# A change to a kernel

A Trainium2 kernel in Tile. Each change is traced through the code before it is run; then its result is given, and at the end why.

## The inputs

From the reference program:

~~~python
kernel_name = 'mk_gnn_resnorm_d1_gnn_r8_b42399'
_drawn_inputs = setup_inputs
def setup_inputs(seed: int=0):
    np.random.seed(seed)
    _w = jnp.asarray
    def _rec_inputs():
        import jax
        import jax.numpy as jnp
        _gk = jax.random.key(seed)
        x = -0.000202 + 1 * jax.random.normal(jax.random.fold_in(_gk, 1), (12500, 128), jnp.float32)
        _s = jax.random.randint(jax.random.fold_in(_gk, 2), (200000,), 0, 12500, jnp.int32)
        _d = jax.random.randint(jax.random.fold_in(_gk, 3), (200000,), 0, 12500, jnp.int32)
        _loop = jnp.arange(12500, dtype=jnp.int32)
        src = jnp.concatenate([_s, _d, _loop])
        dst = jnp.concatenate([_d, _s, _loop])
        _o = jnp.argsort(dst, stable=True)
        src = src[_o]
        dst = dst[_o]
        return (x, src, dst)
    x, src, dst = _rec_inputs()
    def _L0_gnn_setup():
        import jax, jax.numpy as jnp
        import numpy as np
        N_NODES = 6250
        N_EDGES = 100000
        IN_FEAT = 128
        OUT_FEAT = 128
        key = jax.random.key(seed)
        ks = jax.random.split(key, 9)
        s = 1.0 / np.sqrt(IN_FEAT)
        return {'x': jax.random.normal(ks[0], (N_NODES, IN_FEAT), dtype=jnp.float32), 'src': jax.random.randint(ks[1], (N_EDGES,), 0, N_NODES), 'dst': jax.random.randint(ks[2], (N_EDGES,), 0, N_NODES), 'W1': jax.random.uniform(ks[3], (IN_FEAT, OUT_FEAT), jnp.float32, -s, s), 'b1': jax.random.uniform(ks[4], (OUT_FEAT,), jnp.float32, -s, s), 'W2': jax.random.uniform(ks[5], (OUT_FEAT, 1), jnp.float32, -s, s), 'b2': jax.random.uniform(ks[6], (1,), jnp.float32, -s, s), 'W4': jax.random.uniform(ks[7], (IN_FEAT, OUT_FEAT), jnp.float32, -s, s), 'b4': jax.random.uniform(ks[8], (OUT_FEAT,), jnp.float32, -s, s)}
    _L0_gnn_all = _L0_gnn_setup()
    _L0_gnn_in = {k: v for k, v in _L0_gnn_all.items() if k in ('W1', 'b1', 'W2', 'b2', 'W4', 'b4')}
    del _L0_gnn_all
    return {'x': x, 'src': src, 'dst': dst, 'L0_gnn_W1': _L0_gnn_in['W1'], 'L0_gnn_b1': _L0_gnn_in['b1'], 'L0_gnn_W2': _L0_gnn_in['W2'], 'L0_gnn_b2': _L0_gnn_in['b2'], 'L0_gnn_W4': _L0_gnn_in['W4'], 'L0_gnn_b4': _L0_gnn_in['b4']}
def setup_inputs(seed=0):
    import zlib
    import numpy as np
    out = dict(_drawn_inputs(seed))
    spreads = {}
    factors = {'L0_gnn_b1': 26.638}
    for name, (base, spread) in spreads.items():
        noise = np.random.default_rng([zlib.crc32(name.encode()), seed]).standard_normal(out[name].shape)
        drawn = base * np.exp(spread * noise) if base else spread * noise
        out[name] = jnp.asarray(drawn.astype(out[name].dtype))
    for name, factor in factors.items():
        out[name] = (out[name] * factor).astype(out[name].dtype)
    return out
~~~

## The kernel

This version passes the check below. Parts that the changes do not touch are left out, as marked.

~~~python
from contextlib import ExitStack, contextmanager
import concourse.bass as bass
import concourse.tile as tile
from concourse import mybir
from concourse.bass import IndirectOffsetOnAxis, ds
from concourse.masks import make_identity
from concourse._compat import with_exitstack
F32 = mybir.dt.float32
BF16 = mybir.dt.bfloat16
F16 = mybir.dt.float16
I32 = mybir.dt.int32
U16 = mybir.dt.uint16
AF = mybir.ActivationFunctionType
OP = mybir.AluOpType
# ... lines 15 to 17 left out
P = 128
D = 128
K = 8
J = K // 2
KV = 4
BE = K * P
SUB = 2
# ... lines 25 to 28 left out
G = 4
# ... lines 30 to 32 left out
NW = 4
AHEAD = 4
LB = 5
NH = 8
NX = NH // 2
FIRST = P // K
MORE = 10
PLAIN = FIRST + MORE
# ... lines 41 to 45 left out
RG = 4
HK = HR * HS
HQ = HK // P
# ... lines 49 to 51 left out
BP = J * P
RW = BP + HK
NO = 2
NY = 3
W0 = 4
LAST = 121
LISTS = 2
S2 = P // LISTS
CE = 1402
HL = CE // LISTS
WL = HL + 1
BL = BE // LISTS
BPL = BL // 2
HE = HS // LISTS
# ... lines 66 to 87 left out
):
    nc = tc.nc
    N = x.shape[0]
    E = src.shape[0]
    E1 = PLAIN * BE
    NS = PLAIN - (E1 - E) // CE
    NF = PLAIN + (E - E1) // CE
    TAIL = E - E1 - (NF - PLAIN) * CE
    NK = NS // SUB
# ... lines 97 to 100 left out
    assert NS == NF + 1 and NS % SUB == 0 and TAIL <= BL and SUB == 2
    chunks = [(n0, P, TC) for n0 in range(0, N - P * TC + 1, P * TC)]
    n0 = len(chunks) * P * TC
    while n0 < N:
        t = max(1, (N - n0) // P)
        p_ = min(P, (N - n0) // t)
        chunks.append((n0, p_, t))
        n0 += p_ * t
    const = ctx.enter_context(tc.tile_pool(name="const", bufs=1))
# ... lines 110 to 112 left out
    ep = ctx.enter_context(tc.tile_pool(name="edges", bufs=1))
    pp = ctx.enter_context(tc.tile_pool(name="placed", bufs=2))
    sets = [(s0, min(S2, NS - s0), min(S2, NF - s0)) for s0 in range(PLAIN, NS, S2)]
    placed = {0: (const.tile([P, K, PLAIN], I32, name="src0"),
                  const.tile([P, K, PLAIN], BF16, name="rel0"),
                  const.tile([P, K, PLAIN], BF16, name="off0"))}
# ... lines 119 to 121 left out
    def load_first(edges, s0, m):
        t = early(P, I32)[:m * K]
# ... lines 124 to 126 left out
    def load(i):
# ... lines 128 to 144 left out
        with nc.allow_non_contiguous_dma(reason="each block's and each part's first dst"):
            for h in range(LISTS):
                at = slice(h * S2, h * S2 + n)
# ... lines 148 to 152 left out
    of_buf = const.tile([P, HT * RG * HB * HS], F32, name="of")
# ... lines 154 to 163 left out
    base_r = early(NS, I32)[0:1, :]
# ... lines 165 to 178 left out
    load_bases(PLAIN, NS)
    wni = const.tile([P, 2, D], F32, name="wni")
    wneg = wni[:, 0, :]
    ident = wni[:, 1, :]
    make_identity(nc, ident)
    away_i = const.tile([P, P], F32, name="away_i")
    nc.vector.tensor_scalar_mul(away_i, ident, -1.0)
    rows = {}
    for name, v in (("w2_r", W2), ("b4_r", b4)):
# ... lines 188 to 190 left out
    b4_r, w2_r = rows["b4_r"], rows["w2_r"]
# ... lines 192 to 215 left out
    for i, t in enumerate(terms):
        at = slice(i * HALF // 2, i * HALF // 2 + 1)
# ... lines 218 to 228 left out
    gate = fix[:, 512 - 2 * K:].rearrange("p (i k) -> p i k", k=K)
    w2_f = w2_r.rearrange("p (o m) -> p o m", o=1)
    oh_all = const.tile([P, NO * RW], F32, name="oh")
    assert BE <= NO * RW
    y2_buf = [const.tile([P, D], F32, name=f"y2{i}") for i in range(2 * NY)]
    for i, t in enumerate(y2_buf):
# ... lines 235 to 239 left out
    def constants():
        nc.vector.tensor_copy(ident_b, ident)
        nc.vector.tensor_scalar_mul(wneg, wts[:, 0, :], -1.0)
        nc.scalar.activation(fix[:, :WB], iota_row[:, :WB], AF.Copy)
        nc.scalar.activation(w2_b, w2_r, AF.Copy)
        half = const.tile([P, 1], F32, name="half")
        nc.vector.tensor_scalar(half, iota_p, float(HALF), -float(HALF), op0=OP.is_ge, op1=OP.mult)
        nc.vector.tensor_add(half, half, iota_p)
        nc.vector.tensor_scalar(mine, half, float(SW), None, op0=OP.is_lt)
        nc.vector.tensor_scalar(away, half, float(SW), -2.0, op0=OP.is_gt, op1=OP.mult)
# ... lines 250 to 253 left out
        nc.vector.tensor_scalar(node_c, iota_p, float(HT), None, op0=OP.mult)
        nc.vector.tensor_scalar(nodes, iota_row[:, :HT], node_c, -1.0, op0=OP.add, op1=OP.mult)
# ... lines 256 to 258 left out
        nc.vector.tensor_scalar(apart, iota_row[:, :PM], float(HOT), None, op0=OP.mult)
        area_c = const.tile([P, HR], F32, name="area_c")
        nc.vector.tensor_scalar(area_c, iota_row[:, :HR], -float(AREA), float(HR * AREA),
                                op0=OP.mult, op1=OP.add)
        return nodes, (apart, most, area_c)
    wx_buf = [const.tile([P, K, AW], F32, name=f"wx{i}") for i in range(NW)]
    wxh_buf = [const.tile([P, SUB * HQ, AW], F32, name=f"wxh{i}") for i in range(2)]
    for t in wxh_buf:
        nc.vector.memset(t[:, :, D + 1:], 1.0)
    xT_all = const.tile([P, HX, HK], F32, name="xT")
    xT_flat = xT_all.rearrange("p j e -> p (j e)")
    xT_buf = [xT_flat[:, i * G * P:(i + 1) * G * P].rearrange("p (g e) -> p g e", e=P)
              for i in range(2)]
    us_buf = [xT_flat[:, 2 * G * P + i * TC * D:2 * G * P + (i + 1) * TC * D]
              .rearrange("p (t d) -> p t d", d=D) for i in range(2)]
    late_at = 2 * G * P + 2 * TC * D
    assert late_at + 2 * NS <= HX * HK
    hot_src = const.tile([P, NU, RG * HB * HS], F16, name="hot_src")
    hots = {}
    zbuf = [const.tile([P, K, 2 * D], F32, name=f"zbuf{i}") for i in range(NZ)]
    def pairs(s):
        return J if s < NF else JT
    def slots(s):
        return [h * J + j for h in range(2) for j in range(pairs(s))]
# ... lines 283 to 286 left out
    def rows_of(s):
        if s < NH:
            t = zbuf[s // 2].rearrange("p k d -> p (k d)")[:, (s % 2) * BE:(s % 2 + 1) * BE]
            return t.rearrange("p (k d) -> p k d", d=D)
        return zbuf[(s - NH + NX) % NZ]
    gathers = []
    table_steps = []
    paced = {}
    def gather(s):
        (src_i, _, _), i = set_of(s)
        for k in slots(s):
            if gathers:
                rest = nc.gpsimd.engine_nop()
                tc.add_manual_dep(
                    rest.ins, gathers[-1].ins.name,
                    mybir.DependencyInfo(mybir.DependencyClass.NoSync, mybir.DependencyReason.DATA),
                    reason="between two gathers")
                gathers.append(rest)
            ins = nc.gpsimd.indirect_dma_start(
                out=rows_of(s)[:, k, :], out_offset=None, in_=z if s >= NH else x,
                in_offset=IndirectOffsetOnAxis(ap=src_i[:, k, i:i + 1], axis=0))
            waits = [(gathers[-1], mybir.DependencyClass.NoSync)] if gathers else []
            at = (s * K + k) * 4 * len(chunks) // (NH * K) - 6
            if s < NH and 0 <= at < len(table_steps):
                waits.append((table_steps[at], mybir.DependencyClass.Sync))
            if k == 0 and s in paced:
                waits.append((paced[s], mybir.DependencyClass.Sync))
            for other, kind in waits:
                tc.add_manual_dep(
                    ins.ins, other.ins.name,
                    mybir.DependencyInfo(kind, mybir.DependencyReason.DATA), reason="gathers' pace")
            gathers.append(ins)
    base_b = const.tile([1, NK], I32, name="base_b")
    base_f = early(NS)[0:1, :]
    first_c = xT_flat[:, late_at:late_at + NS]
    base_c = xT_flat[:, late_at + NS:late_at + 2 * NS].rearrange("p (b h) -> p b h", h=SUB)
    base_cs = base_c.rearrange("p b h -> p (b h)")
    first_b = const.tile([1, NS], I32, name="first_b")
# ... lines 325 to 329 left out
    def bases(c0, c1, ps):
# ... lines 331 to 336 left out
        pb = ps.tile([P, 2 * P * G], F32, name="px")[:, :c1 - c0]
# ... lines 338 to 346 left out
    def check_bases():
        nc.vector.tensor_copy(bad[:, 0:1], base_c[:, 0:1, 0])
        nc.vector.tensor_scalar(bad[:, 1:2], base_c[:, NK - 1:, 0], -1.0, float(N - WB),
                                op0=OP.mult, op1=OP.add)
# ... lines 351 to 353 left out
        nc.vector.tensor_scalar(bad[:, 3:4], bad[:, 3:4], -1.0, None, op0=OP.mult)
    checked = [4]
    def check(t, width):
# ... lines 357 to 363 left out
        nc.vector.tensor_scalar(bad[:n, c + 1:c + 2], bad[:n, c + 1:c + 2], -1.0, None,
                                op0=OP.mult)
    turn_f, turn_o, turn_r = early(P), early(K * FIRST), early(K * FIRST)
    def first_turned(t, ps):
        n = t.shape[0]
        f = turn_f[:n]
        nc.scalar.activation(f, t, AF.Copy)
        pt = ps.tile([P, 2 * P * G], F32, name="px")[:, :n]
        nc.tensor.transpose(pt, f, ident[:n, :n])
        return pt.rearrange("p (s k) -> p k s", k=K)
    def place_first_src(s0, m, ps, t):
        return nc.scalar.activation(placed[0][0][:, :, s0:s0 + m], first_turned(t, ps), AF.Copy)
    def place_first_dst(s0, m, ps, t):
        pt = first_turned(t, ps)
        def spread_k(t):
            t = t[:, s0:s0 + m].rearrange("p (o s) -> p o s", o=1)
            return t.to_broadcast([P, K, m])
        o = turn_o.rearrange("p (k s) -> p k s", k=K)[:, :, :m]
        nc.vector.tensor_tensor(o, pt, spread_k(first_c), op=OP.subtract)
        r = turn_r.rearrange("p (k s) -> p k s", k=K)[:, :, :m]
        nc.vector.tensor_tensor(r, pt, spread_k(base_cs), op=OP.subtract)
        for j, t in ((1, r), (2, o)):
            nc.scalar.activation(placed[0][j][:, :, s0:s0 + m], t, AF.Copy)
        check(r, WB)
        check(o, SW)
    def place(i, scratch, es, ed, bb, dp):
        s0, n, full = sets[i]
        rows = [slice(0, P)] if full == S2 else [slice(h * S2, h * S2 + full) for h in range(LISTS)]
        lists = [slice(h * S2, h * S2 + n) for h in range(LISTS)]
# ... lines 393 to 396 left out
        v.tensor_scalar(c[:, 0:1], dp, -float(BIG), float(NOT * BIG), op0=OP.mult, op1=OP.add)
        v.tensor_scalar(c[:, 17:18], dp, -float(STEP), float(HR * AREA), op0=OP.mult, op1=OP.add)
# ... lines 399 to 406 left out
        v.tensor_scalar(b[:, 2:3], c[:, 2:3], -1.0, -float(NOT), op0=OP.mult, op1=OP.add)
# ... lines 408 to 412 left out
        nc.scalar.activation(t[:, :HL], ed[:, :HL], AF.Identity, scale=float(BIG), bias=c[:, 0:1])
        left = ep.tile([P, WL], F32, name="ew")
        nc.scalar.activation(left[:, :HL], ed[:, :HL], AF.Identity, scale=float(STEP), bias=c[:, 17:18])
# ... lines 416 to 420 left out
        for j in range(2):
            at = slice(j * C, min(j * C + C, HL))
# ... lines 423 to 425 left out
            q = ep.tile([P, P * G], F32, name="eq")[:, :m]
            v.tensor_sub(q, es[:, at], ed[:, at])
            v.tensor_mul(q, q, step)
            v.scalar_tensor_tensor(t[:, at], step, -loop, t[:, at], op0=OP.mult, op1=OP.add)
# ... lines 430 to 440 left out
        v.scalar_tensor_tensor(key, g, -float(AREA + HOT), es, op0=OP.mult, op1=OP.add)
        yield "k"
        v.tensor_add(left, left, key)
        v.scalar_tensor_tensor(left, t, float(NOT * BIG), left, op0=OP.is_ge, op1=OP.mult)
# ... lines 445 to 454 left out
        for r in range(HR):
            if r:
                v.scalar_tensor_tensor(left, left, float((HR - r + 1) * AREA), left,
                                       op0=OP.is_lt, op1=OP.mult)
# ... lines 459 to 465 left out
        v.scalar_tensor_tensor(t, left, TAKEN / 2, t, op0=OP.is_ge, op1=OP.mult)
# ... lines 467 to 473 left out
        hd = ep.tile([P, P * G], F32, name="eq").bitcast(BF16)
        x = HKL // HQ
        near, far = hd[:, :HK].rearrange("p (q l x) -> p q l x", q=HQ, l=LISTS), hd[:, HK:HK + HKL]
# ... lines 477 to 480 left out
        v.tensor_scalar(high, high, float(-(-(1 << 16) // ((PM + 1) // 2))), None, op0=OP.mult)
# ... lines 482 to 488 left out
        hrel = pp.tile([P, S2, HQ], BF16, name="hrel")
        pt = scratch()[:, :HQ * P].rearrange("p (q j) -> p q j", q=HQ)
        for q in range(HQ):
# ... lines 492 to 494 left out
        for at in (slice(h * S2, (h + 1) * S2) for h in range(LISTS)):
            nc.scalar.activation(hrel[at].rearrange("p j q -> p q j"), pt[at, :, at], AF.Copy)
        hot_s = dram.tile([HR // RG, S2, LISTS, RG * HE], F16, name=f"hot_s{i}")
        rows_d = dram.tile([S2, RW], BF16, name=f"off_d{i}")
        for h, at in enumerate(lists):
            nc.sync.dma_start(hot_s[:, :n, h, :].rearrange("g p e -> p g e"),
                              hi[at].rearrange("p (g e) -> p g e", e=RG * HE))
            nc.sync.dma_start(
                rows_d[:n, BP:].rearrange("p (q l x) -> p q l x", l=LISTS, x=x)[:, :, h, :],
# ... lines 504 to 509 left out
        assert 3 * C <= WL - HKL // 2 and 3 * C < 2 * P * G
        for j in range(NC):
            at = slice(j * C, min(j * C + C, WL))
            m = at.stop - at.start
            pw = scratch()[:, :2 * P * G]
# ... lines 515 to 518 left out
            v.tensor_scalar(mark, mark, -1.0, 1.0, op0=OP.mult, op1=OP.add)
# ... lines 520 to 523 left out
            v.tensor_tensor_scan(odd[:, 1:], mark, keep, c[:, 5:6] if j else 0.0,
                                 op0=OP.mult, op1=OP.add)
            v.tensor_copy(c[:, 5:6], odd[:, m:])
            v.scalar_tensor_tensor(mark, mark, 0.0, odd[:, :m], op0=OP.is_equal, op1=OP.mult,
                                   accum_out=c[:, 6 + j:7 + j])
            v.tensor_add(keep, keep, mark)
            v.scalar_tensor_tensor(w[:, at], t[:, at], float((2 * NOT - 1) * BIG), keep,
                                   op0=OP.min, op1=OP.mult)
            v.tensor_scalar(out_, keep, -1.0, 1.0, op0=OP.mult, op1=OP.add)
# ... lines 533 to 538 left out
            v.scalar_tensor_tensor(move, keep, -float(P + LAST), far_on, op0=OP.mult, op1=OP.add)
# ... lines 540 to 545 left out
        for r in rows:
            v.tensor_scalar(b[r, 1:2], c[r, 4:5], -1.0, float(WL - BL), op0=OP.mult, op1=OP.add)
            v.tensor_sub(b[r, 10:11], c[r, 16:17], c[r, 3:4])
            v.tensor_scalar(b[r, 10:11], b[r, 10:11], -float(HKL + 1), None, op0=OP.add)
            v.tensor_scalar(b[r, 11:12], b[r, 10:11], -1.0, None, op0=OP.mult)
        assert SW + HKL < 2 * LAST and LAST < P - 1 and WL <= 2 * P * G
        for r, m in enumerate([1 << r for r in range(7)] + [LAST]):
# ... lines 553 to 559 left out
        to = ep.tile([P, WL], I32, name="ed")[:, :BL]
        v.tensor_scalar(to, w[:, :BL], BIG.bit_length() - 1, 2 * NOT - 1,
                        op0=OP.logical_shift_right, op1=OP.bitwise_and)
        to = to.rearrange("p (e h) -> p e h", h=2)
        off = ep.tile([P, P * G], F32, name="eq").bitcast(BF16)[:, :BPL]
        nc.scalar.activation(off, to[:, :, 0], AF.Identity, bias=c[:, 1:2])
        for h, at in enumerate(lists):
# ... lines 567 to 569 left out
        nc.scalar.activation(t[:, :BPL], to[:, :, 0], AF.Identity, bias=c[:, 2:3])
        v.tensor_scalar(t[:, BPL:BL], to[:, :, 1], float(NOT), None, op0=OP.is_ge)
        src_i = pp.tile([P, K, S2], I32, name="src_i")
        rel = pp.tile([P, K, S2], BF16, name="rel")
# ... lines 574 to 576 left out
        nc.scalar.activation(f, low, AF.Copy)
        yield "s"
        ends = f.rearrange("p (e h) -> p h e", h=2)
        for e, to in ((ends, src_i), (t[:, :BL].rearrange("p (h e) -> p h e", h=2), rel)):
            pt = scratch()[:, :P * G].rearrange("p (h k e) -> p h k e", h=2, e=P)
            for h in range(2):
                for k in range(BPL // P):
                    nc.tensor.transpose(pt[:, h, k, :], e[:, h, k * P:(k + 1) * P], ident)
            if i:
                yield "c"
            to = to.rearrange("p (h l k) s -> p h l k s", h=2, l=LISTS)
            for h in range(2):
                nc.scalar.activation(
                    to[:, h], pt[:, h].rearrange("p k (l s) -> p l k s", l=LISTS), AF.Copy)
# ... lines 591 to 593 left out
    with tc.manual_schedule(engines={SP}), tc.tile_pool(name="work", bufs=2) as wp, tc.tile_pool(
        name="ps_y", bufs=2, space=bass.MemoryType.PSUM
    ) as ps_y, tc.tile_pool(
        name="ps_l", bufs=1, space=bass.MemoryType.PSUM
    ) as ps_l:
        parts, blocks = {}, {}
# ... lines 600 to 603 left out
        def next_xT():
            xTs.append(xT_buf[len(xTs) % len(xT_buf)])
            return xTs[-1]
        pz = ps_l.tile([P, P * G], F32, name="pz")
        turn_y = [0]
        def y_tile():
            turn_y[0] += 1
            if turn_y[0] % 3 == 0:
                return pz.rearrange("p (g d) -> p g d", d=D)
            return ps_y.tile([P, G, D], F32, name="y")
        def wide():
            return ps_l.tile([P, 2 * P * G], F32, name="px")
# ... lines 616 to 622 left out
        def table_chunk(c, xt):
# ... lines 624 to 626 left out
            px = wide().rearrange("p (t e) -> p t e", e=P)
            for g0 in range(0, m, G):
                at = slice(g0, min(g0 + G, m))
                g = at.stop - g0
                for j in range(g0, at.stop):
                    pe = nc.tensor.transpose(px[:, j, :np_], xt[:np_, j, :], ident[:np_, :np_])
                table_steps.append(pe)
                xT = next_xT()
                nc.scalar.activation(xT[:, :g, :np_], px[:, at, :np_], AF.Copy)
                py = y_tile()[:np_, :g]
                pu = ps_l.tile([P, G, D], F32, name="pd")[:np_, :g]
                for j in range(g):
                    nc.tensor.matmul(py[:, j, :], xT[:, j, :np_], wts[:, 0, :],
# ... lines 640 to 644 left out
                for j in range(g):
                    pe = nc.tensor.matmul(pu[:, j, :], xT[:, j, :np_], wts[:, 1, :],
                                          start=False, stop=j == g - 1)
                table_steps.append(pe)
                nc.scalar.activation(zt[:np_, at, :D], py, AF.Copy)
                nc.scalar.activation(us[:np_, at, :], pu, AF.Copy)
            act = nc.scalar.activation(zt[:np_, :m, D:], xt[:np_, :m, :], AF.Copy)
            for to, t in ((z, zt), (u_d, us)):
                nc.sync.dma_start(
                    to[n0:n0 + np_ * m, :].rearrange("(p t) d -> p t d", t=m), t[:np_, :m, :])
# ... lines 655 to 661 left out
        def load_block(b):
# ... lines 663 to 666 left out
            blocks[b] = {"base": base, "xw": xw}
            y2 = blocks[b]["y2"] = y2_buf[b % NY]
            y2b = blocks[b]["y2b"] = y2_buf[NY + b % NY] if b * SUB >= PLAIN else y2
            x2 = blocks[b]["x2"] = y2 if b >= W0 else x2_buf[b]
            for h in range(SUB):
# ... lines 672 to 675 left out
                to = y2b if h and b * SUB >= PLAIN else x2
                nc.sync.dma_start(to[h * HALF:h * HALF + SW, :], rows)
            if b * SUB >= PLAIN:
# ... lines 679 to 684 left out
                blocks[b]["to_all"] = to_all
        def load_u(b):
            u = blocks[b]["u"] = wp.tile([P, D], F32, name="u", bufs=3)
            nc.sync.dma_start(u[:WB], u_d[ds(blocks[b]["base"], WB), :])
        xwT = early(P)
        def window(b):
            d = blocks[b]
            pw = wide()
            nc.tensor.transpose(pw[:, :P], d["x2"], ident)
            nc.scalar.activation(xwT, pw[:, :P], AF.Copy)
            pw = wide()
            nc.tensor.matmul(pw[:, :D], xwT, wts[:, 0, :], start=True, stop=True)
            for h in range(SUB):
                at = slice(h * HALF, h * HALF + SW)
                nc.scalar.activation(d["y2"][at], pw[at, :D], AF.Copy)
        def one_hot(s):
            b, h = divmod(s, SUB)
            if s < PLAIN:
                half = slice(h * HALF, (h + 1) * HALF)
                oh = oh_all[half, :BE]
                parts[s] = {"oh": oh}
                (_, _, off), i = set_of(s)
                for k0 in range(0, K, G):
                    pd = ps_l.tile([P, G, P], F32, name="pd")
                    pd = pd.rearrange("p k e -> p (k e)").bitcast(BF16)[:, :G * P]
                    for k in range(G):
                        nc.tensor.transpose(pd[:, k * P:(k + 1) * P],
                                            off[:, k0 + k, i:i + 1].to_broadcast([P, P]), ident_b)
                    gap = oh[:, k0 * P:(k0 + G) * P]
                    nc.scalar.activation(gap, pd[half], AF.Abs, scale=mine[half], bias=away[half])
                    nc.scalar.activation(gap, gap, AF.Relu, scale=-1.0, bias=1.0)
                return
            if h:
                return
            at = (b - PLAIN // SUB) % NO * RW
            oh = oh_all[:, at:at + RW]
            blocks[b]["oh"] = oh
            for i in range(SUB):
                parts[s + i] = {"oh": oh[i * HALF:(i + 1) * HALF]}
            nc.scalar.activation(oh, blocks[b]["to_all"], AF.Abs, scale=mine, bias=away)
            nc.scalar.activation(oh, oh, AF.Relu, scale=-1.0, bias=1.0)
        def y_of(s):
            b, h = divmod(s, SUB)
            return blocks[b]["y2b" if h else "y2"][h * HALF:(h + 1) * HALF, :]
# ... lines 729 to 735 stand in the diff
                    px = wide().rearrange("p (k e) -> p k e", e=P)
                    for j in range(J):
# ... lines 738 to 752 stand in the diff
            parts[s]["ow"] = []
            for k0 in range(0, K if s < PLAIN else J, J):
                ow = wp.tile([P, J, WB], F32, name="ow", bufs=4)
                nc.vector.tensor_tensor(
                    ow[:, :n], iota_f.to_broadcast([P, n, WB]),
                    rel[:, k0:k0 + n, i:i + 1].to_broadcast([P, n, WB]), op=OP.is_equal)
                parts[s]["ow"].append(ow)
        def logits(s):
            zs = rows_of(s)
            lg = parts[s]["lg"] = wp.tile([P, K, 1], F32, name="lg")
            y = parts[s]["y"]
            if s < PLAIN:
                for i, h in enumerate(y):
                    w2 = w2_r.rearrange("p (o d) -> p o d", o=1).to_broadcast([P, J, D])
                    nc.vector.scalar_tensor_tensor(h, h, 0.0, w2, op0=OP.max, op1=OP.mult)
                    nc.vector.tensor_reduce(lg[:, i * J:(i + 1) * J, 0], h, AX.X, OP.add)
                return
            h = zs[:, :, :D]
            n = pairs(s)
            half = h.rearrange("p (i k) d -> p i k d", i=2)[:, :, :n, :]
            yy = y[0][:, :n, :].rearrange("p (o k) d -> p o k d", o=1)
            nc.vector.tensor_sub(half, yy.to_broadcast([P, 2, n, D]), half)
            w2 = w2_b.rearrange("p (o d) -> p o d", o=1)
            n = K if s < NF else JT
            tiles = [slice(i, i + n) for i in range(0, K, J if n < K else K)]
            for at in tiles:
                nc.vector.scalar_tensor_tensor(
                    h[:, at, :], h[:, at, :], 0.0, w2.to_broadcast([P, n, D]),
                    op0=OP.max, op1=OP.mult)
            if s % SUB == 0:
                one_hot_w(s)
            for at in tiles:
# ... lines 785 to 787 left out
        def open_gate(s):
            nc.scalar.activation(filled(gate[:, s % 2].rearrange("p (k e) -> p k e", e=1), s),
                                 filled(parts[s]["lg"], s), AF.Sigmoid, bias=b2_c)
        def gate_sums(s):
            wx = wx_buf[s % NW]
            nc.scalar.activation(filled(wx[:, :, D:D + 1], s), filled(parts[s]["lg"], s),
                                 AF.Sigmoid, bias=b2_c)
            if s >= PLAIN:
                (_, rel, _), i = set_of(s)
                nc.scalar.activation(wx[:, J:, D + 1:], rel[:, J:, i:i + 1], AF.Copy)
        def weigh(s):
            zs = rows_of(s)
            if s < PLAIN:
                wx = wx_buf[s % NW]
                for k in range(K):
                    nc.scalar.activation(wx[:, k, :D], zs[:, k, :] if s < NH else zs[:, k, D:],
                                         AF.Copy, scale=wx[:, k, D:D + 1])
                return
            w = gate[:, s % 2].rearrange("p (k e) -> p k e", e=1)
            wx = wx_buf[s % NW][:, :, :D]
            if s < NF:
                xs = zs[:, :KV, D:]
                w, wx = w[:, :KV], wx[:, :KV]
            else:
                xs, w, wx = filled(zs[:, :, D:], s), filled(w, s), filled(wx, s)
            nc.vector.tensor_tensor(wx, xs, w.to_broadcast(list(xs.shape)), op=OP.mult)
        def weigh_rest(s):
            if s < NF:
                wx = wx_buf[s % NW]
                for k in range(KV, K):
                    nc.scalar.activation(wx[:, k, :D], rows_of(s)[:, k, D:], AF.Copy,
                                         scale=wx[:, k, D:D + 1])
# ... lines 820 to 822 left out
        newest = [None]
        fetches = []
        for g, lead in enumerate(LEADS):
            for at in range(PLAIN - lead, NS, HB):
                fetches.append((max(at, PLAIN), g, min(at + HB, NS)))
        fetches.sort()
        fetches = [(*f, i) for i, f in enumerate(fetches)]
# ... lines 830 to 840 left out
        def hot_tiles(f):
# ... lines 842 to 847 left out
            nc.scalar.activation(of, of, AF.Relu, scale=-1.0, bias=1.0)
        def hot_products(f):
# ... lines 850 to 852 left out
            of = of.rearrange("p t (m r e) -> p t r m e", r=RG, e=HE)
            pd = ps_l.tile([P, G, P], F32, name="pd").rearrange("p g e -> p (g e)")[:, :w]
            to = pd.rearrange("p (m r e) -> p r m e", r=RG, e=HE)
            for q in range(RG):
                for t in range(HT):
                    newest[0] = nc.tensor.matmul(to[:, q], tabs[:, g * RG + q, t, :], of[:, t, q],
                                                 start=t == 0, stop=t == HT - 1)
            return pd
        def hot_out(f, pd):
            i0, g, i1, i = f
            pd = pd.rearrange("p (m l e) -> p m l e", l=LISTS, e=RG * HE)
            to = xT_all.rearrange("p j (q l e) -> p j q l e", q=HQ, l=LISTS)
            q, x = divmod(g * RG * HE, HKL // HQ)
            a = i0
            while a < i1:
                j = (a - PLAIN) % HX
                m = min(i1 - a, HX - j)
                nc.scalar.activation(to[:, j:j + m, q, :, x:x + RG * HE], pd[:, a - i0:a - i0 + m], AF.Copy)
                a += m
        def tables():
            for r in range(0, HR, RG):
                nc.sync.dma_start(
                    tabs[:, r:r + RG], x[r * HOT:(r + RG) * HOT, :].rearrange(
                        "(r p t) d -> p r t d", p=P, t=HT))
        def hot_px(b, q):
            n = 2 * P * G // (2 * D)
            t = (blocks[b]["px"] if q < n else pz).rearrange("p (q i d) -> p q i d", i=2, d=D)
            return t[:, q % n]
        def hot_rows(b):
            s = b * SUB
# ... lines 883 to 898 stand in the diff
            for q in range(SUB * HQ):
                h = wp.tile([P, D], F32, name="hh", bufs=1)
                nc.vector.scalar_tensor_tensor(
                    h, hot_px(b, q)[:, 0, :], 0.0, w2_r, op0=OP.max, op1=OP.mult,
                    accum_out=lg[:, q, :])
            wx = d["wxh"] = wxh_buf[b % len(wxh_buf)]
            nc.scalar.activation(wx[:, :, D:D + 1], lg, AF.Sigmoid, bias=b2_c)
        def hot_weights(b):
            d = blocks[b]
            wx = d["wxh"]
            for q in range(SUB * HQ):
                nc.scalar.activation(wx[:, q, :D], hot_px(b, q)[:, 1, :], AF.Copy, scale=wx[:, q, D:D + 1])
            (_, hrel, _), j = hot_set(b * SUB)
            n = SUB * HQ
            d["owh"] = wp.tile([P, n, WB], F32, name="owh")
            nc.vector.tensor_tensor(
                d["owh"], iota_f.to_broadcast([P, n, WB]),
                hrel[:, j:j + SUB, :].rearrange("p j (q o) -> p (j q) o", o=1).to_broadcast([P, n, WB]),
                op=OP.is_equal)
        def shift(b):
            sh = blocks[b]["sh"] = wp.tile([P, WB], F32, name="sh")
            if b * SUB < PLAIN:
                nc.vector.tensor_scalar(sh[:WB, :WB], lag[:WB, :WB], step_c[:WB, b:b + 1],
                                        None, op0=OP.is_equal)
                return
            nc.scalar.activation(sh[:WB, :WB], lag[:WB, :WB], AF.Abs, scale=-1.0, bias=step_c[:WB, b:b + 1])
            nc.scalar.activation(sh[:WB, :WB], sh[:WB, :WB], AF.Relu, scale=-1.0, bias=1.0)
        def products(to, terms, first, last):
            for i, (one, w) in enumerate(terms):
                newest[0] = nc.tensor.matmul(to if len(w.shape) == 3 else to[:, 0, :], one, w,
                                             start=first and i == 0, stop=last and i == len(terms) - 1)
        def sums_of(b):
            pa = ps_l.tile([P, P * G], F32, name="pa")[:WB, :2 * AW]
            blocks[b]["pa"] = pa.rearrange("p (h c) -> p h c", h=2)
        def add_up(s):
            d = parts.pop(s)
            b, h = divmod(s, SUB)
            if h == 0:
                sums_of(b)
            wx = wx_buf[s % NW]
            terms = [(d["ow"][k // J][:, k % J, :], wx[:, k, :]) for k in range(K)]
            if h and b:
                terms.append((blocks[b]["sh"][:WB, :WB], carry[0][:WB]))
            products(blocks[b]["pa"], terms, h == 0, h == 1)
        def add_block(b):
            sums_of(b)
            d = blocks[b]
            terms = []
            for s in range(b * SUB, b * SUB + SUB):
                wx = wx_buf[s % NW].rearrange("p (h k) d -> p k h d", h=2)
                terms += [(parts[s]["ow"][0][:, k, :], wx[:, k]) for k in range(pairs(s))]
                parts.pop(s)
            terms += [(d["owh"][:, q, :], d["wxh"][:, q, :]) for q in range(SUB * HQ)]
            terms.append((d["sh"][:WB, :WB], carry[0][:WB]))
            products(d["pa"], terms, True, True)
        def total(b):
            d = blocks[b]
            pa = d["pa"]
            a = d["a"] = carry[0] = wp.tile([P, AW], F32, name="a", bufs=3)
            nc.scalar.activation(a[:WB], pa[:, 0 if b * SUB < PLAIN else 1, :], AF.Copy)
        def finish(b):
            d = blocks[b]
# ... lines 961 to 964 left out
        def own(b):
            d = blocks[b]
# ... lines 967 to 969 left out
            nc.scalar.activation(sw[:WB], a[:WB, D:], AF.Copy, bias=1.0)
            nc.scalar.activation(own_f[:WB], d["xw"][:WB], AF.Copy, scale=sw[:WB, 0:1])
            d["deg"] = a[:WB, D + 1:] if plain else sw[:WB, 1:]
        rooted = []
        def root():
            for sd, mv, of in rooted:
                m = len(of)
                nc.vector.reciprocal(sd[:WB, :m], sd[:WB, :m])
                ready.extend((base, vb[:WB], mv[:WB, j, 0:1], sd[:WB, j:j + 1])
                             for j, (base, vb) in enumerate(of))
            rooted.clear()
        def normalize(b):
            root()
            d = blocks.pop(b)
            mine = own_f[:WB]
            nc.vector.tensor_sub(mine, mine, d["a"][:WB, :D])
            if not batch:
                batch.append((wp.tile([P, LB, 2], F32, name="mv"), []))
# ... lines 988 to 990 left out
            nc.vector.scalar_tensor_tensor(
                v[:WB], d["u"][:WB], d["deg"], mine, op0=OP.mult, op1=OP.add)
# ... lines 993 to 995 left out
            of.append((d["base"], v))
            left = NK - 1 - b
            if len(of) == LB or left < 3:
# ... lines 999 to 1001 left out
                rooted.append((sd, mv, of))
# ... lines 1003 to 1005 left out
            for _ in range(min(1 if left >= 12 else 3, len(ready))):
                base, vb, mean, rstd = ready.pop(0)
                o = wp.tile([P, D], F32, name="o", bufs=2)
                nc.vector.tensor_scalar(o[:WB], vb, mean, rstd, op0=OP.subtract, op1=OP.mult)
# ... lines 1010 to 1015 left out
        def chunk():
            c = len(done)
            xts.extend(table_load(i) for i in range(len(xts), min(c + 3, len(chunks))))
            done.append(table_chunk(c, xts[c]))
        first = place_first_src(0, FIRST, ps_l, src_f)
        gathered = [0]
        def gather_first():
            while gathered[0] < AHEAD and (gathered[0] + 1) * len(chunks) <= (len(done) + 1) * NH:
                gather(gathered[0])
# ... lines 1025 to 1037 left out
        where = [lambda: ps_l.tile([P, P * G], F32, name="pa")]
# ... lines 1039 to 1051 left out
        with after(done[7]):
            bases(FIRST, NS, ps_l)
# ... lines 1054 to 1059 left out
        turns = {max(s0 - S2 - 2 * AHEAD, PLAIN): i for i, (s0, _, _) in enumerate(sets) if i}
        edges = {}
        with after(done[9]):
            window(0)
            for s in (0, 1):
                one_hot(s)
                if s == 0:
                    spread_y(0)
# ... lines 1068 to 1070 left out
        def fetch_step(s):
            for f in rest_of:
                if f[0] - 5 == s:
                    hot_tiles(f)
                    tiled.append(f)
        credit = [0.0]
        cost = {"k": 0.85, "s": 3.5, "m": 2.5, "z": 0.0, "c": 0.0, None: 0.0}
        def spend(kinds, most=NS):
# ... lines 1079 to 1081 left out
                most -= 1
        def early_part(s):
            b, h = divmod(s, SUB)
            if s == NH:
                tables()
            credit[0] = min(credit[0] + 5.5, 5.5) if s < PLAIN - 5 else 200.0
            spend("k" if s < NH else "ksm")
            if s == PLAIN - 4:
                credit[0] = 200.0
                spend("ksmz")
                assert steps[0] is None
                credit[0] = 0.0
            now = 2 * (s - (PLAIN - 9))
            due = fetches[now:now + 2] if 0 <= now < len(LEADS) else []
            for f in due + [f for f in rest_of if max(f[0] - 8, PLAIN - 3) == s]:
                hot_load(f)
            if h == 0:
                fetch(b + 2)
                if b + 1 < W0:
                    window(b + 1)
                if b:
                    load_u(b - 1)
# ... lines 1104 to 1111 stand in the diff
                one_hot(s + 2)
            if s:
                add_up(s - 1)
            if h == 0 and b:
                total(b - 1)
                finish(b - 1)
                own(b - 1)
                shift(b)
            if h and b:
                normalize(b - 1)
            for f in due:
                hot_tiles(f)
                hot_out(f, hot_products(f))
            if tiled:
                opened.append((tiled[0], hot_products(tiled.pop())))
            if opened:
                hot_out(*opened.pop())
            fetch_step(s)
            if s + 2 >= PLAIN:
                one_hot(PLAIN + 2 * h)
            if s == PLAIN - 2:
                hot_rows(PLAIN // SUB)
        for s in range(PLAIN):
            early_part(s)
        load_u(PLAIN // SUB - 1)
        add_up(PLAIN - 1)
        total(PLAIN // SUB - 1)
        finish(PLAIN // SUB - 1)
# ... lines 1140 to 1151 stand in the diff
            if s in turns:
                edges[s + 3] = turns[s], load(turns[s])
            if s in edges:
                i, loaded = edges.pop(s)
                assert steps[0] is None
                steps[:] = place(i, lambda: where[0](), *loaded), "k"
            for f in rest_of:
                if f[0] - 8 == s:
                    hot_load(f)
            if h == 0:
                fetch(b + 2)
                if b - 1 in blocks and "u" not in blocks[b - 1]:
                    load_u(b - 1)
            done_b = h == 1 and PLAIN // SUB <= b - 1 < NK
            if opened:
                hot_out(*opened.pop())
            if h == 1:
                advance("c")
            if s < NS:
                logits(s)
            spread_ahead(s)
            if h == 0 and PLAIN // SUB <= b - 1 < NK:
                add_block(b - 1)
# ... lines 1175 to 1180 stand in the diff
            if done_b:
                total(b - 1)
            if s < NS:
                if h == 0:
                    hot_logits(b)
                else:
                    shift(b)
                weigh(s)
            if done_b:
                finish(b - 1)
            if h == 1:
                spend("kz", 1)
            if h == 0 and b < NK:
                hot_weights(b)
            if s < NS:
                gate_sums(s)
            if done_b:
                own(b - 1)
            if s < NS:
                weigh_rest(s)
            if h == 1:
                spend("kz")
            elif b < NK:
                where[0] = lambda: blocks[b]["px"]
# ... lines 1205 to 1207 left out
            if h and s + 3 < NS:
                one_hot(s + 3)
            fetch_step(s)
        with tc.manual_schedule(engines=IN_ORDER):
            for s in range(PLAIN, NS + 4):
                part(s)
    bad_i = const.tile([P, 1], I32, name="bad_i")
    with tc.tile_pool(name="post_ps", bufs=1, space=bass.MemoryType.PSUM) as pps:
        one = const.tile([P, 1], F32, name="one")
        nc.vector.tensor_reduce(one, bad, AX.X, OP.max)
        pb = pps.tile([P, P], F32, name="pb2")
        nc.tensor.transpose(pb, one.to_broadcast([P, P]), ident)
        nc.vector.tensor_reduce(one, pb, AX.X, OP.max)
        nc.vector.tensor_scalar(bad_i, one, 0.0, None, op0=OP.is_gt)
    flag = nc.values_load(bad_i[0:1, 0:1], min_val=0, max_val=1)
    with tc.If(flag > 0):
        any_dst(tc, x, out, src, dst, wneg, wts, b1, W2, b2_c, b4, b4_r, ident, iota_row, iota_p, eps_c)
def any_dst(tc, x, out, src, dst, wneg, wts, b1, W2, b2_c, b4, b4_r, ident, iota_row, iota_p, eps_c):
    nc = tc.nc
    N = x.shape[0]
    E = src.shape[0]
# ... lines 1229 to 1232 left out
    if N % P:
        groups.append((NF, 1, N % P))
    with tc.tile_pool(name="g_dram", bufs=1, space=bass.MemoryType.DRAM) as dram:
        z = dram.tile([NR, 2 * D], F32, name="z")
        acc = dram.tile([NR, AW], F32, name="acc")
        with tc.tile_pool(name="g_pre", bufs=1) as ep:
# ... lines 1239 to 1248 left out
        with tc.tile_pool(name="g_tab", bufs=2) as tp, tc.tile_pool(
            name="g_tab_ps", bufs=2, space=bass.MemoryType.PSUM
        ) as tps:
            for t0, nt, n in groups:
# ... lines 1253 to 1259 left out
                for j in range(nt):
                    px = tps.tile([P, P], F32, name="gpx")
                    nc.tensor.transpose(px[:, :n], xs[:n, j, :], ident[:n, :n])
                    xT = tp.tile([P, P], F32, name="gxT")
                    nc.scalar.activation(xT[:, :n], px[:, :n], AF.Copy)
                    py = tps.tile([P, D], F32, name="gpy")
                    nc.tensor.matmul(py[:n], xT[:, :n], wneg, start=True, stop=True)
                    nc.scalar.activation(ny[:n, j, :], py[:n], AF.Copy)
                nc.sync.dma_start(rows[:, :, :D], ny[:n, :nt, :])
        with tc.tile_pool(name="gen1", bufs=1) as g1, tc.tile_pool(
            name="gen", bufs=2
        ) as gp, tc.tile_pool(name="gen_ps", bufs=2, space=bass.MemoryType.PSUM) as gps:
# ... lines 1272 to 1276 left out
            w2_r = g1.tile([P, D], F32, name="w2_r")
            for t, v in ((b1_r, b1), (w2_r, W2), (b4_r, b4)):
                nc.sync.dma_start(
                    t, bass.AP(tensor=v.tensor, offset=v.offset, ap=[[0, P], [1, D]]))
            def block(e0, n_k, n_p):
                n_e = n_k * n_p
                si = gp.tile([P, K], I32, name="gsi")
                di = gp.tile([P, K], I32, name="gdi")
                with nc.allow_non_contiguous_dma(reason="an edge to a partition"):
# ... lines 1286 to 1288 left out
                df = gp.tile([P, K], F32, name="gdf")
                nc.vector.tensor_copy(df[:n_p, :n_k], di[:n_p, :n_k])
                for k, n in enumerate([n_p] * n_k):
# ... lines 1292 to 1302 left out
                    nc.vector.scalar_tensor_tensor(
                        hs[:n], h[:n], 0.0, w2_r[:n], op0=OP.max, op1=OP.mult, accum_out=lg[:n])
# ... lines 1305 to 1307 left out
                    nc.vector.tensor_scalar(m[:n, :D], zs[:n, D:], m[:n, D:D + 1], None,
                                            op0=OP.mult)
                    pd = gps.tile([P, P], F32, name="gpd")
                    nc.tensor.transpose(pd[:, :n], df[:n, k:k + 1].to_broadcast([n, P]),
                                        ident[:n, :n])
# ... lines 1313 to 1318 left out
                    nc.scalar.activation(a[:n], pm[:n], AF.Copy)
                    e = gp.tile([P, P], F32, name="ge")
                    c = gp.tile([P, 4], F32, name="gc")
                    nc.vector.scalar_tensor_tensor(
                        e[:n, :n], same[:n, :n], 1.0, lower[:n, :n], op0=OP.mult, op1=OP.mult,
# ... lines 1324 to 1327 left out
                    to = gp.tile([P, 1], I32, name="gto")
                    nc.vector.tensor_add(to[:n], c[:n, 3:4], df[:n, k:k + 1])
                    nc.gpsimd.indirect_dma_start(
                        out=acc, out_offset=IndirectOffsetOnAxis(ap=to[:n, :1], axis=0),
                        in_=a[:n], in_offset=None, compute_op=OP.add)
            whole = E // BE * BE
            with tc.For_i(0, whole, BE) as e:
                block(e, K, P)
# ... lines 1336 to 1339 left out
        with tc.tile_pool(name="g_fin", bufs=2) as fp, tc.tile_pool(
            name="g_fin_ps", bufs=2, space=bass.MemoryType.PSUM
        ) as fps:
            for t0, nt, n in groups:
                for j in range(nt):
# ... lines 1345 to 1349 left out
                    px = fps.tile([P, P], F32, name="fpx")
                    nc.tensor.transpose(px[:, :n], xs[:n], ident[:n, :n])
                    xT = fp.tile([P, P], F32, name="fxT")
                    nc.scalar.activation(xT[:, :n], px[:, :n], AF.Copy)
                    py = fps.tile([P, D], F32, name="fpy")
                    nc.tensor.matmul(py[:n], xT[:, :n], wts[:, 1, :], start=True, stop=True)
# ... lines 1356 to 1360 left out
                    nc.vector.scalar_tensor_tensor(
                        v[:n], xs[:n], sw[:n], a[:n, :D], op0=OP.mult, op1=OP.subtract)
                    nc.vector.scalar_tensor_tensor(
                        v[:n], u[:n], a[:n, D + 1:], v[:n], op0=OP.mult, op1=OP.add)
# ... lines 1365 to 1372 left out
                    nc.vector.tensor_scalar(
                        o[:n], v[:n], mv[:n, 0:1], sd[:n], op0=OP.subtract, op1=OP.mult)
                    nc.scalar.dma_start(out[r0:r0 + n, :], o[:n])
_INS = ['x', 'src', 'dst', 'L0_gnn_W1', 'L0_gnn_b1', 'L0_gnn_W2', 'L0_gnn_b2', 'L0_gnn_W4', 'L0_gnn_b4']
def kernel(**inputs):
# ... lines 1378 to 1382 left out
    for name in _INS:
        a = _np.ascontiguousarray(inputs[name])
        arrays[f"in_{name}_dram"] = a
        args.append(nc.dram_tensor(f"in_{name}_dram", a.shape, mybir.dt.from_np(a.dtype), kind="ExternalInput").ap())
    shape = tuple(inputs['x'].shape)
    args.append(nc.dram_tensor("out_0_dram", shape, F32, kind="ExternalOutput").ap())
# ... lines 1389 to 1392 left out
~~~

## The check

Each version is built for the chip and then run in the instruction-level simulator with its race detector on. The run must end, and the outputs must be finite and agree with the reference within bounds. A version can fail by a data race, a semaphore race, a deadlock, NaN or inf, wrong values, a read of memory that it has not written, or a refusal by the build. The simulator fills memory that was never written with NaN and refuses most reads of bytes that still belong to an earlier tile. Tile gives a tile its slot at its first write; tiles of one tag take their slots in the order in which the code first writes them, while other ready work may be reordered; a deadlock over slots is found when the kernel is built. The race detector takes semaphore waits and drains, with what follows from them, as order. Queue order serves between TensorE's matmuls and transposes, except in the row-tile case below; on another engine it does not order a compute instruction's write after an earlier compute instruction's read, whatever the distance. It also counts as data races, when nothing orders them, two engines on one PSUM bank and 32-partition quadrant, reads included; two matmuls from different row tiles of one tiling mode into one bank and quadrant; and two Pool instructions in which different Q7 cores both read or both write the same 16 partitions, the cores being counted from each operand's start partition. A wait on an engine's compute instruction covers its earlier compute instructions. Most reads of SBUF or PSUM bytes last written under another tensor's name are refused, padding included.

## Change 1, to the kernel above

~~~diff
--- before.py
+++ after.py
@@ -729,7 +729,7 @@
         def spread_y(s):
             d = parts[s]
             d["y"] = []
-            for k0 in range(0, K if s < PLAIN else J, J):
+            for k0 in range(0, K, J):
                 y = y_tile() if s < PLAIN - 1 else ps_y.tile([P, G, D], F32, name="y")
                 d["y"].append(y)
                 if s < NH:
@@ -738,15 +738,26 @@
                         nc.tensor.transpose(px[:, j, :], rows_of(s)[:, k0 + j, :], ident)
                     xT = next_xT()
                     nc.scalar.activation(xT, px[:, :J, :], AF.Copy)
-                if NH <= s < PLAIN:
+                else:
                     nc.tensor.matmul(y, away_i, rows_of(s)[:, k0:k0 + J, :D], start=True, stop=False)
-                for j in range(J if s < PLAIN else pairs(s)):
+                for j in range(J):
                     last = nc.tensor.matmul(y[:, j, :], d["oh"][:, (k0 + j) * P:(k0 + j + 1) * P],
-                                     y_of(s), start=not NH <= s < PLAIN,
-                                     stop=s >= PLAIN or s >= NH and j == J - 1)
+                                     y_of(s), start=s < NH, stop=s >= NH and j == J - 1)
                     if s < NH:
                         last = nc.tensor.matmul(y[:, j, :], xT[:, j, :], wneg, start=False, stop=True)
             return last
+        def spread_pair(b):
+            ys = []
+            for h in range(SUB):
+                y = ps_y.tile([P, G, D], F32, name="y")
+                parts[b * SUB + h]["y"] = [y]
+                ys.append(y)
+            for j in range(J):
+                for h, y in enumerate(ys):
+                    s = b * SUB + h
+                    if j < pairs(s):
+                        nc.tensor.matmul(y[:, j, :], parts[s]["oh"][:, j * P:(j + 1) * P], y_of(s),
+                                         start=True, stop=True)
         def one_hot_w(s):
             (_, rel, _), i = set_of(s)
             n = pairs(s)
@@ -883,16 +894,18 @@
             blocks[b]["px"] = wide()
             j = (s - PLAIN) % HX
             xT = xT_all[:, j:j + SUB, :]
-            for h in range(SUB):
-                for q in range(HQ):
-                    to = hot_px(b, h * HQ + q)
-                    at = slice(q * P, (q + 1) * P)
-                    nc.tensor.matmul(to, xT[:, h, at], wni, start=True, stop=False)
-                    oh, y = parts[s + h]["oh"], y_of(s + h)
-                    if h:
-                        oh, y = blocks[b]["oh"], blocks[b]["y2b"]
-                    newest[0] = nc.tensor.matmul(to[:, 0, :], oh[:, BP + q * P:BP + (q + 1) * P], y,
-                                                 start=False, stop=True)
+            tiles = [(h, q) for h in range(SUB) for q in range(HQ)]
+            for i, (h, q) in enumerate(tiles):
+                nc.tensor.matmul(hot_px(b, i)[:, 1, :], xT[:, h, q * P:(q + 1) * P], ident,
+                                 start=i % 2 == 0, stop=False, is_transpose=True, skip_group_check=True)
+            for i, (h, q) in enumerate(tiles):
+                nc.tensor.matmul(hot_px(b, i)[:, 0, :], xT[:, h, q * P:(q + 1) * P], wneg,
+                                 start=False, stop=False, skip_group_check=True)
+            for q in range(HQ):
+                for h in range(SUB):
+                    newest[0] = nc.tensor.matmul(
+                        hot_px(b, h * HQ + q)[:, 0, :], parts[s + h]["oh"][:, BP + q * P:BP + (q + 1) * P],
+                        y_of(s + h), start=False, stop=True, skip_group_check=True)
         def hot_logits(b):
             d = blocks[b]
             lg = wp.tile([P, SUB * HQ, 1], F32, name="lgh")
@@ -1104,8 +1117,10 @@
             gather(s + AHEAD)
             one_hot_w(s)
             logits(s)
-            for t in range(s + 1, s + 2 if s + 1 < PLAIN else s + 3):
-                spread_y(t)
+            if s + 1 < PLAIN:
+                spread_y(s + 1)
+            else:
+                spread_pair(PLAIN // SUB)
             gate_sums(s)
             weigh(s)
             if s + 2 < PLAIN:
@@ -1140,12 +1155,10 @@
         own(PLAIN // SUB - 1)
         normalize(PLAIN // SUB - 1)
         def spread_ahead(s):
-            if s + 2 < NS:
-                spread_y(s + 2)
-                if PLAIN + AHEAD <= s + 3 < NS:
-                    if s >= PLAIN + 4:
-                        paced[s + 3] = newest[0]
-                    gather(s + 3)
+            if PLAIN + AHEAD <= s + 3 < NS:
+                if s >= PLAIN + 4:
+                    paced[s + 3] = newest[0]
+                gather(s + 3)
         def part(s):
             b, h = divmod(s, SUB)
             credit[0] = min(credit[0] + 2.1, 5.0)
@@ -1175,6 +1188,7 @@
             if tiled:
                 opened.append((tiled[0], hot_products(tiled.pop())))
             if h == 1 and b + 1 < NK:
+                spread_pair(b + 1)
                 hot_rows(b + 1)
             if s < NS:
                 open_gate(s)
~~~

### Trace

1. The hunks.
- `spread_y`: now always runs `range(0, K, J)`; the `else` takes every s ≥ NH; flags `start=s < NH`. Touches tags "y", "px", `pz`.
- New `spread_pair(b)`: two `ps_y` tiles "y", matmuls interleaved over h.
- `hot_rows`: three loops replace one; a transpose into `[:, 1, :]`, a `wneg` matmul into `[:, 0, :]`, a one-hot matmul into `[:, 0, :]` from `parts[s + h]["oh"]` and `y_of(s + h)` for both h. Touches "px" and `pz`.
- `early_part`: `spread_y(s + 1)` below PLAIN, otherwise `spread_pair(13)`.
- `spread_ahead`: loses `spread_y(s + 2)` and the guard `s + 2 < NS`.
- `part`: `spread_pair(b + 1)` ahead of `hot_rows(b + 1)`.

2. Constants. K = 8, J = 4, G = 4, PLAIN = 16 + 10 = 26, E = 412500, E1 = 26624. E − E1 = 385876 = 275·1402 + 326, so NF = 301, TAIL = 326, NS = 302, NK = 151. HALF, HQ, HR, HS and JT are defined in lines left out; `h * HALF` slices of 128 partitions with SUB = 2 point to HALF = 64. `y2_buf` tiles, tables and "y" shapes are unchanged.

3. `spread_y`. Is it still called with s ≥ PLAIN? The printed calls are `spread_y(0)` and `spread_y(s + 1)` under `s + 1 < PLAIN`, so s ≤ 25. For s < 8 the old flags were start True, stop False; the new ones are `s < NH` True and stop False. For 8 ≤ s ≤ 25 start was False and stop `j == J - 1`; equal now. Behaviour is the same.

4. `spread_pair` banks. A "y" tile is [128, 4, 128] fp32, 2 KiB, one bank; `ps_y` has `bufs=2`. h = 0 uses operands on partitions 0–63, h = 1 on 64–127: two row tiles. They write `ys[0]` and `ys[1]`, two live tiles in two banks. Each matmul is start and stop on its own 128 columns, so cleared bits lose no partial sum. On the last block, b = 150, part 301 writes `pairs(301)` = JT columns and `logits` reads `y[0][:, :n, :]` with the same n.

5. "y" slots. At s = 25, y(25) holds both slots (`s < PLAIN - 1` is false) and `logits(25)` precedes `spread_pair(13)` in the code. In `part(27)`, `logits(27)` precedes `spread_pair(14)`, and y(26) was read in `part(26)`. Both slots are released by earlier instructions; no cycle. Slot reuse across row tiles goes through the VectorE accesses in `logits` and the release, which is semaphore order. Inputs: `one_hot(s + 3)` at the end of `part(27)` makes block 15's oh, used in `part(29)`; block 14's comes from `one_hot(PLAIN + 2 * h)` at s = 25. `parts[28]` exists in `part(27)`.

6. `spread_ahead`. `s + 3 < NS` implies `s + 2 < NS`; the gathers 30..301 are issued as before.

7. `hot_rows` geometry. `n = 2 * P * G // (2 * D)` = 4. "px" is 1024 fp32, two banks: tile i covers columns 256i..256i+255, so tiles 0,1 lie in bank A, tiles 2,3 in bank B, and tiles 4,5 in `pz`, one bank of 512 columns holding two tiles. So SUB·HQ ≤ 6. The branch to `pz` is reached only with SUB·HQ > 4, which gives HQ = 3. The value itself stands in lines left out; `RW = BP + HK` and the `pz` branch agree with it.

8. Written bits. First loop: `start=i % 2 == 0` falls on the first write in each bank (i = 0, 2, 4) and clears that bank's bits on all four quadrants. The Trainium skill, page "PSUM — Partial Sum Buffer", states that a matmul without the first flag overwrites where the bit is clear and adds where it is set. Odd transposes overwrite their `[:, 1, :]` columns. Second loop: the `[:, 0, :]` columns have clear bits, so the `wneg` product overwrites. Third loop adds the one-hot product. The sums match the old `xT @ wni` plus one-hot, provided an fp32 transpose with start False leaves the bank's bits alone; even if it cleared them, only finished `[:, 1, :]` data precedes it. The transpose is fp32 in, fp32 out, [128,128] with `ident`: legal operands. What `skip_group_check` admits is not printed.

9. Values of the third loop. `parts[s + 1]["oh"]` is `oh[64:128]` and `y_of(s + 1)` is `y2b[64:128]`; both start at partition 64. The old h = 1 form used all 128 partitions of `blocks[b]["oh"]` with `y2b`, whose upper load is `to[h * HALF:h * HALF + SW]`; its lower half is set in left-out lines. The new form contracts over the half that holds the loaded rows, as the old `spread_y` did with the same operands.

10. Row tiles in the third loop. Do the two halves share a bank? The target is tile `h * HQ + q`. With HQ = 3:
- q = 0: h = 0 → tile 0, bank A; h = 1 → tile 3, bank B.
- q = 1: h = 0 → tile 1, bank A; h = 1 → tile 4, `pz`.
- q = 2: h = 0 → tile 2, bank B; h = 1 → tile 5, `pz`.
Bank B receives tile 3 from row tile 64 (second matmul) and tile 2 from row tile 0 (fifth matmul). Both contract over 64 rows, one tiling mode, and both write partitions 0–127, all four quadrants. Between them stand only two other TensorE matmuls and no wait: they belong to one tile "px", touch disjoint columns, and no other engine accesses "px" until `hot_logits`. The check does not accept queue order across row tiles. The same skill page says different row tiles may not use one bank at once, that software must synchronise them, and that disjoint columns do not help. The removed `if h: oh, y = blocks[b]["oh"], blocks[b]["y2b"]` was what kept the h = 1 matmul at 128 rows and out of the 64-row mode. With HQ = 2 the halves would fall in banks A and B separately, but then the `pz` branch would be dead code.

11. `pz` across blocks. It takes only row tile 64 and full-array writes in `hot_rows`; the ScalarE and VectorE reads of the previous block are ordered by tile dependencies. At s = 24, `hot_rows(13)` follows `spread_y(25)`, which avoids `pz`. No further conflict arises there.

12. Weighing. Slots, flags and values close. The open fault is bank B of "px": tiles 2 and 3 written from row tiles 0 and 64 with no semaphore between, first in `hot_rows(13)` at s = 24 and again in every block. It rests on HQ = 3, inferred in step 7. The forecast is a PSUM bank data race; a refusal over the new matmul flags is a lesser possibility that the printed lines do not show.

Verdict before the run: it fails with a data race (chance of passing: 27 in 100).

### Result

The version failed with a data race.

~~~text
PsumBankConflict: PSUM bank conflict (core 0): PE WRITE(px_4048) and the earlier PE WRITE(px_4048) both use PSUM bank 5, partitions 0-31, and nothing orders them: the earlier instruction is PE instruction #1443 and engine PE is only synchronized with PE instructions through #1426. PSUM collision: two Tensor Engine matmuls from different row tiles (stationary operands at SBUF partitions 64 and 0, tiling mode 64x128) write the same PSUM bank quadrant (partitions 0-127 and 0-127) without ordering. The PE array runs different row tiles of one tiling mode concurrently; on trn2 this is NRT error 1004 (PSUM_COLLISION) at 4 or more fp32 columns per matmul and silently wrong sums at 1-2 columns.
Prior Instruction I-4062 :  PE Matmult wait:S[DMAHW1_49]>=304 out=[dt.float32@px_4048_set+768:[[1024, 128], [1, 128]]] in=[dt.float32@y24_144_set+8192:[[128, 64], [1, 128]], dt.float32@oh_139_set+115200:[[1792, 64], [1, 128]]] start_tensor_calc=False stop_tensor_calc=True tile_size=(64, 128) tile_position=(64, 0) 
Current Instruction I-4065 :  PE Matmult out=[dt.float32@px_4048_set+512:[[1024, 128], [1, 128]]] in=[dt.float32@y21_141_set:[[128, 64], [1, 128]], dt.float32@oh_139_set+768:[[1792, 64], [1, 128]]] start_tensor_calc=False stop_tensor_calc=True tile_size=(64, 128) tile_position=(0, 0) 
~~~

## Trying a fix

Step 10 found this: `px_4048` offsets 768 and 512 are tiles 3 and 2 in bank 5, written from partitions 64 and 0 in mode 64x128. Three tiles per half over three banks force one mixed bank; its h = 1 tile can take the old 128-row operands, outside that mode.

~~~diff
--- before.py
+++ after.py
@@ -904,7 +904,10 @@
             for q in range(HQ):
                 for h in range(SUB):
+                    oh, y = parts[s + h]["oh"], y_of(s + h)
+                    if h and q == 0:
+                        oh, y = blocks[b]["oh"], blocks[b]["y2b"]
                     newest[0] = nc.tensor.matmul(
-                        hot_px(b, h * HQ + q)[:, 0, :], parts[s + h]["oh"][:, BP + q * P:BP + (q + 1) * P],
-                        y_of(s + h), start=False, stop=True, skip_group_check=True)
+                        hot_px(b, h * HQ + q)[:, 0, :], oh[:, BP + q * P:BP + (q + 1) * P],
+                        y, start=False, stop=True, skip_group_check=True)
         def hot_logits(b):
             d = blocks[b]
~~~

Tile 3 becomes a full-array write, so bank B holds only row tile 0 in the 64-row mode; bank A holds only row tile 0 and `pz` only row tile 64. The 128-row operands stood in the passing kernel, where full and half matmuls already shared bank B. No memory is added. The remaining risk is a second fault hidden by this one, likely in the written-bit order or the pair's slots. Chance of passing: 80 in 100.

The patched version passed the check.

The passing run confirms that tile 3 as a full-array write leaves the second bank of "px" without the forbidden pair; it was not run on a chip. This cures the fault, giving up the half-row form for one of six one-hot products. "force one mixed bank" holds only for the 256-column tiles of `hot_px`: three 128-column products fit one bank per half, another place to mend. "`pz` only row tile 64" holds only within `hot_rows`: `y_tile` also puts products of both halves in `pz`, for parts before the last of the first `PLAIN`.

## Why change 1 failed

The Trainium skill, page "PSUM — Partial Sum Buffer", states the rule that the check applies: two matmuls from different row tiles of one tiling mode must not write one bank and quadrant unordered.

In the earlier kernel, `if h: oh, y = blocks[b]["oh"], blocks[b]["y2b"]` protected these lines, since only row tile 0 used the 64-row mode there.

A chip would be harmed where the two overlap: at 128 columns the page reports error 1004 (not run).

The trace in hindsight. Step 10 decided it, and the run of the patched version bears it out.

One slip in step 2 is found: it lists HQ among the names defined in lines left out, but `HQ = HK // P` is printed; what it rests on that is left out is HR and HS, from which `HK = HR * HS` comes. The verdict does not rest on it.

Steps 2 and 7 inferred HALF = 64 and HQ = 3, whose values rest on left-out lines. The message confirms both: `tile_size=(64, 128)`, and the row of 1792 gives RW = 896, HK = 384, HQ = 3. The doubt over `skip_group_check` in steps 8 and 12 is settled, since the patched version passed with the flags. The names `y21_141` and `y24_144` fit block 13, likely the first call, as step 12 said. The trace named no second fault, and the patched version showed none.

To carry over. When a change narrows a matmul's operands to part of the partitions, so that matmuls run as different row tiles of one tiling mode, map every output offset to its 2 KiB PSUM bank and check that no bank and quadrant is written from two row tiles without a semaphore wait or a drain that orders them.
